# Sharing the clipping of the attention exponentials between the Vector engine and GpSimd in a raw-semaphore Flamingo block

A Trainium2 kernel in raw Bass, reviewed for correctness before it was run.

## The reference

~~~python
import numpy as np
import jax
import jax.numpy as jnp
def _softmax(x, axis=-1):
    return jax.nn.softmax(x, axis=axis)
def _gelu(x):
    return jax.nn.gelu(x, approximate=True)
def _silu(x):
    return jax.nn.silu(x)
def _sigmoid(x):
    return jax.nn.sigmoid(x)
def _layernorm(x, axis=-1, eps=1e-05):
    m = jnp.mean(x, axis=axis, keepdims=True)
    v = jnp.var(x, axis=axis, keepdims=True)
    return (x - m) / jnp.sqrt(v + eps)
def _scatter_add(tgt, idx, src, axis=0):
    return tgt.at[idx].add(src)
def _segment_sum(src, seg, n):
    return jax.ops.segment_sum(src, seg, n)
kernel_name = 'mk_flamingo_gated_d1_seqx_r8_f6076b'
def setup_inputs(seed: int=0):
    np.random.seed(seed)
    _w = jnp.asarray
    def _rec_inputs():
        import jax
        import jax.numpy as jnp
        _rk = jax.random.key(seed)
        x = -0.0003929 + 0.9999 * jax.random.normal(jax.random.fold_in(_rk, 1), (32, 100, 256), jnp.float32)
        _lenS = 100 - jax.random.randint(jax.random.fold_in(_rk, 7), (32,), 0, max(1, 100 // 4) + 1, jnp.int32)
        _lenS2 = 1444 - jax.random.randint(jax.random.fold_in(_rk, 8), (32,), 0, max(1, 1444 // 4) + 1, jnp.int32)
        _ctx_2048P = jax.random.normal(jax.random.fold_in(_rk, 11), (32, 16, 256), jnp.float32)
        _ctx_2048c = jax.random.dirichlet(jax.random.fold_in(_rk, 511), 0.3 * jnp.ones((16,), jnp.float32), (32, 1444))
        _ctx_2048t = jnp.einsum('bsk,bkd->bsd', _ctx_2048c, _ctx_2048P)
        _ctx_2048t = _ctx_2048t * jax.lax.rsqrt(jnp.mean(jnp.square(_ctx_2048t)) + 1e-12) * 0.953939
        ctx_2048 = -0.000514642 + 1.00011 * (_ctx_2048t + 0.3 * jax.random.normal(jax.random.fold_in(_rk, 611), (32, 1444, 256), jnp.float32))
        _validS = jnp.arange(100)[None, :] < _lenS[:, None]
        _validS2 = jnp.arange(1444)[None, :] < _lenS2[:, None]
        _causal = jnp.tril(jnp.ones((100, 100), dtype=bool))
        mask_BxS2_ik0 = jnp.where(jnp.broadcast_to(_validS2[:, :], (32, 1444)), 0, 1).astype(jnp.int32)
        _g = jax.random.normal(jax.random.fold_in(_rk, 9001), (2, 1), jnp.float32)
        _g = jnp.sign(_g) * jnp.maximum(jnp.abs(_g), 1.0) + (_g == 0) * 1.0
        g_xattn = _g[0]
        g_ffn = _g[1]
        return (x, ctx_2048, mask_BxS2_ik0, g_xattn, g_ffn)
    x, ctx_2048, mask_BxS2_ik0, g_xattn, g_ffn = _rec_inputs()
    def _L0_xattn_setup():
        import jax, jax.numpy as jnp
        import numpy as np
        import math
        H = 256
        NH = 16
        HD = H // NH
        EPS_LN = 1e-05
        RES_SCALE_MAX = 0.3
        def _nan_clean(x, lim=10000.0):
            return jnp.nan_to_num(x, nan=0.0, posinf=lim, neginf=-lim)
        key = jax.random.key(seed)
        ks = jax.random.split(key, 12)
        B, S, T = (4, 256, 32)
        std = 1.0 / math.sqrt(H)
        return {'hidden_states': jax.random.normal(ks[0], (B, S, H), jnp.float32), 'audio_tokens': jax.random.normal(ks[1], (B, T, H), jnp.float32), 'attention_mask': jax.random.randint(ks[2], (B, T), 0, 2, jnp.int32), 'Wq': jax.random.normal(ks[3], (H, H), jnp.float32) * std, 'bq': jnp.zeros((H,), jnp.float32), 'Wk': jax.random.normal(ks[4], (H, H), jnp.float32) * std, 'bk': jnp.zeros((H,), jnp.float32), 'Wv': jax.random.normal(ks[5], (H, H), jnp.float32) * std, 'bv': jnp.zeros((H,), jnp.float32), 'Wo': jax.random.normal(ks[6], (H, H), jnp.float32) * std, 'bo': jnp.zeros((H,), jnp.float32), 'ln_gamma': jnp.ones((H,), jnp.float32), 'ln_beta': jnp.zeros((H,), jnp.float32), 'residual_scale': jnp.float32(0.05)}
    _L0_xattn_all = _L0_xattn_setup()
    _L0_xattn_in = {k: v for k, v in _L0_xattn_all.items() if k in ('Wq', 'bq', 'Wk', 'bk', 'Wv', 'bv', 'Wo', 'bo', 'ln_gamma', 'ln_beta', 'residual_scale')}
    del _L0_xattn_all
    def _L0_ffn_setup():
        import jax, jax.numpy as jnp
        import numpy as np
        D_MODEL = 256
        HIDDEN = 704
        BATCH, SEQ = (4, 256)
        def _activation_quant(x):
            scale = 127.0 / jnp.clip(jnp.max(jnp.abs(x), axis=-1, keepdims=True), 1e-05, None)
            xq = jnp.clip(jnp.round(x * scale), -128.0, 127.0) / scale
            return x + jax.lax.stop_gradient(xq - x)
        def _weight_quant(w):
            scale = 1.0 / jnp.clip(jnp.mean(jnp.abs(w)), 1e-05, None)
            wq = jnp.clip(jnp.round(w * scale), -1.0, 1.0) / scale
            return w + jax.lax.stop_gradient(wq - w)
        def _bitlinear(x, w):
            return jnp.einsum('bsi,oi->bso', _activation_quant(x), _weight_quant(w))
        key = jax.random.key(seed)
        kx, k1, k2, k3 = jax.random.split(key, 4)
        x = jax.random.normal(kx, (BATCH, SEQ, D_MODEL), dtype=jnp.float32)
        w1 = jax.random.normal(k1, (HIDDEN, D_MODEL), dtype=jnp.float32) * 0.02
        w2 = jax.random.normal(k2, (HIDDEN, D_MODEL), dtype=jnp.float32) * 0.02
        w3 = jax.random.normal(k3, (D_MODEL, HIDDEN), dtype=jnp.float32) * 0.02
        return {'x': x, 'w1': w1, 'w2': w2, 'w3': w3}
    _L0_ffn_all = _L0_ffn_setup()
    _L0_ffn_in = {k: v for k, v in _L0_ffn_all.items() if k in ('w1', 'w2', 'w3')}
    del _L0_ffn_all
    return {'x': x, 'ctx_2048': ctx_2048, 'mask_BxS2_ik0': mask_BxS2_ik0, 'g_xattn': g_xattn, 'g_ffn': g_ffn, 'L0_xattn_Wq': _L0_xattn_in['Wq'], 'L0_xattn_bq': _L0_xattn_in['bq'], 'L0_xattn_Wk': _L0_xattn_in['Wk'], 'L0_xattn_bk': _L0_xattn_in['bk'], 'L0_xattn_Wv': _L0_xattn_in['Wv'], 'L0_xattn_bv': _L0_xattn_in['bv'], 'L0_xattn_Wo': _L0_xattn_in['Wo'], 'L0_xattn_bo': _L0_xattn_in['bo'], 'L0_xattn_ln_gamma': _L0_xattn_in['ln_gamma'], 'L0_xattn_ln_beta': _L0_xattn_in['ln_beta'], 'L0_xattn_residual_scale': _L0_xattn_in['residual_scale'], 'L0_ffn_w1': _L0_ffn_in['w1'], 'L0_ffn_w2': _L0_ffn_in['w2'], 'L0_ffn_w3': _L0_ffn_in['w3']}
def reference(x, ctx_2048, mask_BxS2_ik0, g_xattn, g_ffn, L0_xattn_Wq, L0_xattn_bq, L0_xattn_Wk, L0_xattn_bk, L0_xattn_Wv, L0_xattn_bv, L0_xattn_Wo, L0_xattn_bo, L0_xattn_ln_gamma, L0_xattn_ln_beta, L0_xattn_residual_scale, L0_ffn_w1, L0_ffn_w2, L0_ffn_w3):
    import jax
    import jax.numpy as jnp
    def _L0_xattn_ref(hidden_states, audio_tokens, attention_mask, Wq, bq, Wk, bk, Wv, bv, Wo, bo, ln_gamma, ln_beta, residual_scale):
        import jax, jax.numpy as jnp
        import numpy as np
        import math
        H = 256
        NH = 16
        HD = H // NH
        EPS_LN = 1e-05
        RES_SCALE_MAX = 0.3
        def _nan_clean(x, lim=10000.0):
            return jnp.nan_to_num(x, nan=0.0, posinf=lim, neginf=-lim)
        B, S, _ = hidden_states.shape
        T = audio_tokens.shape[1]
        hs = _nan_clean(hidden_states).astype(jnp.float32)
        at = _nan_clean(audio_tokens).astype(jnp.float32)
        def proj(x, W, b, L):
            y = x @ W.T + b
            return y.reshape(B, L, NH, HD).transpose(0, 2, 1, 3)
        q = _nan_clean(proj(hs, Wq, bq, S))
        k = _nan_clean(proj(at, Wk, bk, T))
        v = _nan_clean(proj(at, Wv, bv, T))
        scale = max(math.sqrt(HD), 1e-08)
        scores = jnp.einsum('bhsd,bhtd->bhst', q, k) / scale
        scores = jnp.clip(scores, -50.0, 50.0)
        scores = jnp.nan_to_num(scores, nan=0.0, posinf=50.0, neginf=-50.0)
        attend = (attention_mask.astype(jnp.float32) > 0.5)[:, None, None, :]
        scores = jnp.where(attend, scores, -10000.0)
        scores = jnp.clip(scores, -50.0, 50.0)
        probs = jax.nn.softmax(scores, axis=-1)
        probs = jnp.nan_to_num(probs, nan=0.0, posinf=1.0, neginf=0.0)
        probs = probs / (probs.sum(axis=-1, keepdims=True) + 1e-08)
        ctx = jnp.einsum('bhst,bhtd->bhsd', probs, v)
        ctx = ctx.transpose(0, 2, 1, 3).reshape(B, S, H)
        delta = _nan_clean(ctx @ Wo.T + bo)
        rs = jnp.clip(residual_scale, 0.0, RES_SCALE_MAX)
        delta = rs * delta
        mu = delta.mean(axis=-1, keepdims=True)
        var = jnp.mean((delta - mu) ** 2, axis=-1, keepdims=True)
        delta = (delta - mu) / jnp.sqrt(var + EPS_LN) * ln_gamma + ln_beta
        return delta
    def _L0_ffn_ref(x, w1, w2, w3):
        import jax, jax.numpy as jnp
        import numpy as np
        D_MODEL = 256
        HIDDEN = 704
        BATCH, SEQ = (4, 256)
        def _activation_quant(x):
            scale = 127.0 / jnp.clip(jnp.max(jnp.abs(x), axis=-1, keepdims=True), 1e-05, None)
            xq = jnp.clip(jnp.round(x * scale), -128.0, 127.0) / scale
            return x + jax.lax.stop_gradient(xq - x)
        def _weight_quant(w):
            scale = 1.0 / jnp.clip(jnp.mean(jnp.abs(w)), 1e-05, None)
            wq = jnp.clip(jnp.round(w * scale), -1.0, 1.0) / scale
            return w + jax.lax.stop_gradient(wq - w)
        def _bitlinear(x, w):
            return jnp.einsum('bsi,oi->bso', _activation_quant(x), _weight_quant(w))
        h = jax.nn.silu(_bitlinear(x, w1)) * _bitlinear(x, w2)
        return _bitlinear(h, w3)
    x = x + jnp.tanh(g_xattn[0]) * _L0_xattn_ref(_layernorm(x, axis=-1), ctx_2048, mask_BxS2_ik0, L0_xattn_Wq, L0_xattn_bq, L0_xattn_Wk, L0_xattn_bk, L0_xattn_Wv, L0_xattn_bv, L0_xattn_Wo, L0_xattn_bo, L0_xattn_ln_gamma, L0_xattn_ln_beta, L0_xattn_residual_scale)
    x = x + jnp.tanh(g_ffn[0]) * _L0_ffn_ref(_layernorm(x, axis=-1), L0_ffn_w1, L0_ffn_w2, L0_ffn_w3)
    return x
_drawn_inputs = setup_inputs
def setup_inputs(seed=0):
    import zlib
    import numpy as np
    out = dict(_drawn_inputs(seed))
    spreads = {'L0_xattn_bq': (0.0, 0.294),
     'L0_xattn_bk': (0.0, 0.8),
     'L0_xattn_bv': (0.0, 0.1),
     'L0_xattn_bo': (0.0, 0.1),
     'L0_xattn_ln_gamma': (1.0, 0.2),
     'L0_xattn_ln_beta': (0.0, 0.1)}
    factors = {'L0_ffn_w1': 8.0, 'L0_ffn_w2': 8.0, 'L0_ffn_w3': 8.0}
    for name, (base, spread) in spreads.items():
        noise = np.random.default_rng([zlib.crc32(name.encode()), seed]).standard_normal(out[name].shape)
        drawn = base * np.exp(spread * noise) if base else spread * noise
        out[name] = jnp.asarray(drawn.astype(out[name].dtype))
    for name, factor in factors.items():
        out[name] = (out[name] * factor).astype(out[name].dtype)
    return out
~~~

## The kernel before

This version passed the check below.

Parts that the change does not touch are left out, as marked.

~~~python
from contextlib import ExitStack
import math
import numpy as np
import concourse.bass as bass
from concourse import mybir
class Batch:
    def __init__(self, n, pair, par, base=0):
        self.n, self.pair, self.par, self.base = n, pair, par, base
        self.row = n - base
    def plus(self, d):
        return Batch(self.n + d, self.pair + (self.par + d) // 2, (self.par + d) % 2, self.base)
class Steps:
    def __init__(self, *names):
        self.names = names
    def after(self, batch, name):
        return batch.n * len(self.names) + (self.names.index(name) + 1)
    def after_row(self, batch, name):
        return batch.row * len(self.names) + (self.names.index(name) + 1)
def whole(n, base=0):
    return Batch(base + n, (base + n) // 2, n % 2, base)
def flamingo_block(nc, x, ctxT, maskT, g_xattn, g_ffn, wqT, bq, wkT, bk, wvT, bv, woT, bo,
                   gamma, beta, res_scale, w1T, w2T, w3T, out):
    f32, f32r = mybir.dt.float32, mybir.dt.float32r
    bf16, i32 = mybir.dt.bfloat16, mybir.dt.int32
    ALU, ACT, AX = mybir.AluOpType, mybir.ActivationFunctionType, mybir.AxisListType
    NB, S, H = x.shape
    T = ctxT.shape[2]
    F = w1T.shape[1]
    P = 128
    KT = H // P
    HD = 16
    QR = 32
    NQ = P // QR
    NG = NB * S // P
    RING = 2 * P
    NPR = KT * NQ
    PW = 2 * S
    NT = -(-T // P)
    TT = -(-T // NT)
    TL = [min(TT, T - n * TT) for n in range(NT)]
    NCH = 3
    TPC = NT // NCH
    CW = TPC * TT
    CL = [sum(TL[TPC * u:TPC * (u + 1)]) for u in range(NCH)]
    STEPS = 2
    SPB = 4
    SW = SPB * PW
    EW = NPR * PW
    NSC = 2
    NE = 6
    VISIT = 4
    NKS = 2
    LAG = 2
    ITEM = 4
    FH = F // 2
    FT = -(-F // P)
    FL = F - (FT - 1) * P
    EPS = 1e-5
    QMAX = 127.0
    MAGIC = 12582912.0
    CLIP = 50.0
    E_LO, E_HI = float(np.exp(-CLIP)), float(np.exp(CLIP))
    FMAX = float(np.finfo(np.float32).max)
    INF_TO = 10000.0
    PREPARED = [(0, 5), (0, 9), (1, 1)]
    assert NB * S % P == 0 and 2 * NT % NE == 0 and (STEPS * NT) % NSC == 0 and NB % 2 == 0 and NB >= 8
    assert all(c % 2 == 0 for c in CL) and STEPS * SW == EW
    es = ExitStack()
    with es:
        def sb(name, shape, dt=f32):
            return es.enter_context(nc.sbuf_tensor(name, shape, dt))
        def bank(name):
            return es.enter_context(nc.psum_tensor(name, [P, 512], f32))
        def sem(name):
            return es.enter_context(nc.semaphore(name))
# ... lines 76 to 114 left out
        v_sb = sb("v_sb", [TT, NT, NPR, 3, HD])
        hi_b = [sb(f"hi_b{i}", [TT, NT]) for i in range(2)]
        e_sb = [sb(f"e_sb{i}", [P, EW]) for i in range(NE)]
        zt, pT, oT = sb("zt", [P, KT, S]), sb("pT", [P, KT, S]), sb("oT", [P, KT, RING])
        zs = zt
# ... lines 120 to 131 left out
        y_out = sb("y_out", [P, H])
        wk = e_sb[4][:, 0:KT * H].rearrange("p (k n) -> p k n", k=KT)
        wv = e_sb[5][:, 0:KT * H].rearrange("p (k n) -> p k n", k=KT)
        bv_rep = dn_p[:, 0:KT * P].rearrange("p (k n) -> p k n", k=KT)
        gb_row, bo_row = e_sb[5][0:1, KT * H:KT * H + 2 * H], y_out[0:1, :]
        bv_row = dl[0:1, :]
        w1s = [th[:, :], gs[:, :]]
# ... lines 139 to 141 left out
        sc = [es.enter_context(nc.psum_tensor(f"sc{i}", [P, 2, 512], f32)) for i in range(NSC)]
# ... lines 143 to 145 left out
        mb16 = mb[:, :].bitcast(bf16)
        s_wk, s_wq, s_wv = sem("s_wk"), sem("s_wq"), sem("s_wv")
        s_bias, s_gates, s_rows = sem("s_bias"), sem("s_gates"), sem("s_rows")
        s_w, s_w3, s_mask = sem("s_w"), sem("s_w3"), sem("s_mask")
        s_setp, s_setv = sem("s_setp"), sem("s_setv")
        s_seta, s_sett = sem("s_seta"), sem("s_sett")
        waited, waited_pool, waited_sp = sem("waited"), sem("waited_pool"), sem("waited_sp")
        x_loaded = [sem(f"x_loaded{i}") for i in range(2)]
        c_loaded = [sem(f"c_loaded{i}") for i in range(2)]
        q_stacked = [sem(f"q_stacked{i}") for i in range(2)]
        k_stacked_last = sem("k_stacked_last")
        k_stacked = [sem(f"k_stacked{u}") for u in range(NCH)]
        stored = sem("stored")
        res_loaded = [sem(f"res_loaded{i}") for i in range(2)]
        pool_res, dve_att = sem("pool_res"), sem("dve_att")
        odd_known, care_known = sem("odd_known"), sem("care_known")
        care_c, care_k, care_v = sem("care_c"), sem("care_k"), sem("care_v")
        care_x, care_q, care_d, care_y = sem("care_x"), sem("care_q"), sem("care_d"), sem("care_y")
        sc_ready, exp_done = sem("sc_ready"), sem("exp_done")
        clip_done, pv_done = sem("clip_done"), sem("pv_done")
        pe_ctx, pe_x, pe_q, pe_post = sem("pe_ctx"), sem("pe_x"), sem("pe_q"), sem("pe_post")
        split_done, k_lo_done = sem("split_done"), sem("k_lo_done")
        k_hi_done, v_done, act_post = sem("k_hi_done"), sem("v_done"), sem("act_post")
        dve_x, dve_q, dve_post = sem("dve_x"), sem("dve_q"), sem("dve_post")
        act_x, act_q, result_done = sem("act_x"), sem("act_q"), sem("result_done")
        pool_x, pool_mask, pool_post = sem("pool_x"), sem("pool_mask"), sem("pool_post")
        CLEAN = ("gt", "lt", "pos", "nan", "put_gt", "put_lt")
        SPLIT = Steps(*(f"{p}{u}" for u in range(NCH) for p in ("hi", "lo")))
        CTX = Steps(*(f"{w}{u}{i}" for u in range(NCH) for w in ("k", "v") for i in range(2)))
        KE = Steps(*(f"{u}{o}" for u in range(NCH) for o in range(KT)))
        VE = Steps(*(f"{u}{i}" for u in range(NCH) for i in range(2)))
        TILE = Steps(*range(NT))
        SCORE = Steps(*range(NT * STEPS))
        X_V, Q_V = Steps("stats", "aggr", "var", "xn"), Steps("hi", "lo")
        Q_A = Steps(*(f"bd{k}{a}" for k in range(KT) for a in range(2)))
        A_V = Steps("p0", "z0", "p1", "z1", "zs", "rz", "oT")
        D_V = Steps("dl", "stats", "aggr", "var", "dg", "x1", "stats2", "aggr2",
                    "var2", "x2n", "amax", "ainv", "as", "round", "x2q",
                    "ha0", "hb0", "ha1", "hb1", "hmax", "hinv", "hs", "hround", "hq", "cy")
        D_P = Steps("r", "rstd2", "ct", "cu")
        D_T = Steps("delta", "x2T", "g0", "u0", "g1", "u1", "hT", "y")
        D_A = Steps("x2T", "t0", "g0", "u0", "t1", "g1", "u1", "hT")
        pieces = [slice(a, min(a + H, CW)) for a in range(0, CW, H)]
        GUARD_C = Steps(*(f"{u}{k}{i}{c}" for u in range(NCH) for k in range(KT) for i in range(len(pieces))
                          for c in CLEAN))
        GUARD_K = Steps(*(f"{u}{o}{i}{c}" for u in range(NCH) for o in range(KT) for i in range(len(pieces))
                          for c in ("sum", *CLEAN, "hi", "lo")))
        GUARD_V = Steps(*(f"{n}{a}{c}" for n in range(NT) for a in range(2) for c in ("sum", *CLEAN, "less")))
        GUARD_X = Steps("norm", *CLEAN)
        GUARD_Q = Steps(*(f"{k}{c}" for k in range(KT) for c in CLEAN))
        GUARD_D = Steps("sum", *CLEAN)
        GUARD_Y = Steps("y", "nan")
        SETP = {name: i + 1 for i, name in enumerate(("zero", "fill", "identf", "identb", "rest"))}
        SETA = {name: i + 1 for i, name in enumerate(("tanh", "bvb0", "bvb1", "wv_hi", "abs0", "abs1", "abs2", "abs3",
                                                      "abs4", "abs5"))}
        def c_slot(b, u):
            g = b.plus(u)
            before = 3 * b.pair + (3 * b.par + u) // 2
            return g.par, before
        def e_slot(b, n):
            return (NT * b.par + n) % NE
        def stacked_count(b, u):
            own = b.base or isinstance(b.n, int) and b.n == NB - 1
            return 16 * 3 * NQ * (b.n + 1) - (16 * 3 * (NQ - NQ // 2) if own and u == NCH - 1 else 0)
        def asked(b):
            return (b.row + 1) // 2 + 1 + (NB // 2 + 1 if b.base else 0)
        def half_of(b):
            return slice(0, S) if b.row % 2 else slice(S, 2 * S)
        def full_group(b):
            g = S * (b.row + 1) // P - 1
            if b.row < 0 or g < S * b.row // P:
                return None
            return whole(g, NG if b.base else 0)
        def res_count(g):
            return 16 * (g.row // 2 + 1 + ((NG + 1 - g.row % 2) // 2 if g.base else 0))
        def ring(row, count):
            start = row % RING
            first = min(count, RING - start)
            return [(0, slice(start, start + first))] + ([(first, slice(0, count - first))] if first < count else [])
        x_rows, out_rows = x.rearrange("b s h -> (b s) h"), out.rearrange("b s h -> (b s) h")
        def st_slot(b, u):
            return (NCH * b.par + u) % NKS
        SETV = {}
        def setup_names():
# ... lines 230 to 233 left out
            for i, n in enumerate(names):
                SETV[n] = i + 1
            return names
        setup = setup_names()
        block = es.enter_context(nc.Block())
# ... lines 239 to 245 left out
        def _(sp):
            def load_x(b):
                sp.dma_start(x_in[b.par][:, :], x[bass.ds(b.row, 1), :, :].rearrange("o s h -> (o s) h")
                             ).then_inc(x_loaded[b.par], 16)
            def load_c(b, u):
                slot, _n = c_slot(b, u)
# ... lines 252 to 254 left out
            def stack_k(b, u, quads=range(NQ)):
                slot, _n = c_slot(b, u)
                sp.wait_ge(k_lo_done, KE.after(b, f"{u}{KT - 1}"))
                if not (isinstance(b.n, int) and b.n == 0 and u < NKS):
                    ob, ou = (b, u - NKS) if u >= NKS else (b.plus(-1), u - NKS + NCH)
                    if b.base:
                        sp.sem_inc(waited_sp, 1)
                    sp.wait_ge(sc_ready, SCORE.after(ob, STEPS * TPC * (ou + 1) - 1))
                for j in quads:
                    for part, src in enumerate((k_hi, k_hi, k_lo)):
# ... lines 265 to 270 left out
            def load_res(g):
                if g.row >= 2:
                    sp.wait_ge(dve_post, D_V.after(g.plus(-2), "x1"))
                elif g.base:
                    sp.wait_ge(dve_post, D_V.after(whole(NG - 1), "x1"))
                sp.dma_start(x_res[g.par][:, :], x_rows[P * g.row:P * (g.row + 1), :]).then_inc(res_loaded[g.par], 16)
            load_x(whole(0))
            sp.dma_start(wk, wkT.rearrange("(k p) n -> p k n", p=P)).then_inc(s_wk, 16)
# ... lines 279 to 283 left out
            def load_mask():
                sp.wait_ge(s_setp, SETP["zero"])
                sp.dma_start(m_in[:, 0:NT - 1, :], maskT[0:(NT - 1) * TT, :].rearrange("(n p) b -> p n b", p=TT)
                             ).then_inc(s_mask, 16)
                sp.dma_start(m_in[0:TL[-1], NT - 1, :], maskT[(NT - 1) * TT:T, :]).then_inc(s_mask, 16)
            def load_first_weights():
                for k in range(KT):
# ... lines 291 to 323 left out
            def passes(base):
# ... lines 325 to 334 left out
                load_x(whole(2, base))
                stack_k(whole(0, base), 0, range(NQ) if base else range(NQ // 2))
                sp.wait_ge(split_done, SPLIT.after(whole(0, base), "lo1"))
                load_c(whole(1, base), 0)
# ... lines 339 to 342 left out
                batch(whole(NB - 2, base), True, True, False)
                batch(whole(NB - 1, base), True, False, False, range(NQ) if base else range(NQ // 2))
                last = full_group(whole(NB - 1, base))
                store(last.plus(-1))
# ... lines 347 to 349 left out
            again(sp, passes)
        @block.gpsimd
        def _(pool):
            nc.gpsimd.memset(hi_all[:, NT - 1, :], 0.0)
            nc.gpsimd.memset(w3s[:, (FT - 1) * H:FT * H], 0.0).then_inc(s_setp, 1)
            nc.gpsimd.memset(identf[:, :], 0.0)
            nc.gpsimd.memset(identb[:, :], 0.0)
            nc.gpsimd.memset(ones[:, :], 1.0)
            nc.gpsimd.memset(minus_half[:, :], -0.5).then_inc(s_setp, 1)
            pool.wait_ge(s_setp, SETP["fill"])
            for m in (identf, identb):
                nc.gpsimd.affine_select(out=m[:, :], in_=m[:, :], compare_op=ALU.not_equal, fill=1.0, base=0,
                                        pattern=[[-1, P]], channel_multiplier=1).then_inc(s_setp, 1)
            nc.gpsimd.memset(v_sb[:, :, :, 1:2, :], 1.0 + 1e-8)
            nc.gpsimd.memset(hq[:, F:FT * P], 0.0)
            nc.gpsimd.memset(watch[:, :, :], 0.0).then_inc(s_setp, 1)
            def alone():
                pool.sem_inc(waited_pool, 1)
            def mask_of(b):
                pool.wait_ge(s_setv, SETV["hi_all"])
                if b.n >= 2:
                    pool.wait_ge(clip_done, TILE.after(b.plus(-2), NT - 1))
                nc.gpsimd.tensor_copy(hi_b[b.par][:, :],
                                      hi_all[:, :, bass.ds(b.row, 1)].rearrange("p n o -> p (n o)")
                                      ).then_inc(pool_mask, 1)
            def x_rstd_of(b):
                pool.wait_ge(dve_x, X_V.after(b, "var"))
                nc.gpsimd.tensor_tensor(x_rstd[:, :], x_ve[:, :], minus_half[0:S, :], ALU.pow).then_inc(pool_x, 1)
            def residual(g):
                pool.wait_ge(res_loaded[g.par], res_count(g))
                if not g.base and g.row == 0:
                    pool.wait_ge(s_setv, SETV["beta"])
                alone()
                nc.gpsimd.tensor_tensor(x_res[g.par][:, :], x_res[g.par][:, :], beta_t[:, :], ALU.add
                                        ).then_inc(pool_res, 1)
            def delta_rstd(b):
                pool.wait_ge(dve_post, D_V.after(b, "var"))
                nc.gpsimd.tensor_tensor(d_r[:, :], d_ve[:, :], minus_half[:, :], ALU.pow).then_inc(pool_post, 1)
            def x1_rstd(b):
                pool.wait_ge(dve_post, D_V.after(b, "var2"))
                nc.gpsimd.tensor_tensor(d_rstd[:, :], d_ve[:, :], minus_half[:, :], ALU.pow).then_inc(pool_post, 1)
            def ffn_factors(b):
                pool.wait_ge(dve_post, D_V.after(b, "ainv"))
                nc.gpsimd.tensor_tensor(tiny[:, 4:5], tiny[:, 3:4], k_tanh[:, :], ALU.mult).then_inc(pool_post, 1)
                pool.wait_ge(pool_post, D_P.after(b, "ct"))
                alone()
                nc.gpsimd.tensor_scalar(tiny[:, 5:6], tiny[:, 4:5], tiny[:, 3:4], wmean[:, 1:2], ALU.mult, ALU.mult
                                        ).then_inc(pool_post, 1)
            def stack_q(b):
                pool.wait_ge(dve_q, Q_V.after(b, "lo"))
                alone()
                for j in range(NQ):
                    for part, src in enumerate((bd_hi, bd_lo, bd_hi)):
                        nc.gpsimd.dma_start(
                            q_st[b.par][QR * part:QR * (part + 1), j, :, :].bitcast(f32),
                            src[QR * j:QR * (j + 1), :, :, :].rearrange("p k a s -> p k (a s)").bitcast(f32)
                        ).then_inc(q_stacked[b.par], 16)
            def stack_last(b):
                slot, _n = c_slot(b, NCH - 1)
                pool.wait_ge(k_lo_done, KE.after(b, f"{NCH - 1}{KT - 1}"))
                alone()
                pool.wait_ge(sc_ready, SCORE.after(b, STEPS * TPC * (NCH - NKS) - 1))
                for j in range(NQ // 2, NQ):
                    for part, src in enumerate((k_hi, k_hi, k_lo)):
                        nc.gpsimd.dma_start(
                            k_st[st_slot(b, NCH - 1)][QR * part:QR * (part + 1), j, :, 0:CL[-1]].bitcast(f32),
                            src[slot][QR * j:QR * (j + 1), :, 0:CL[-1]].bitcast(f32)
                        ).then_inc(k_stacked_last, 16)
            def batch(b, nxt, nxt2=True):
                gd = full_group(b.plus(-1))
                for n in range(NT):
                    if n == 3:
                        if nxt:
                            mask_of(b.plus(1))
                        if gd:
                            delta_rstd(gd)
                        if not nxt and not b.base:
                            stack_last(b)
                    if n == 4 and gd:
                        x1_rstd(gd)
                    if n == 5 and gd:
                        ffn_factors(gd)
                    if n == 8 and nxt:
                        stack_q(b.plus(1))
                    if n == 11 and full_group(b):
                        residual(full_group(b))
                    if n == 11 and nxt2 and b.row + 3 < NB:
                        x_rstd_of(b.plus(3))
            def passes(base):
                if base:
                    nc.gpsimd.memset(big_pos, INF_TO)
                    nc.gpsimd.memset(big_neg, -INF_TO).then_inc(care_known, 1)
                x_rstd_of(whole(0, base))
                stack_q(whole(0, base))
# ... lines 444 to 454 left out
            passes(0)
            again(pool, passes)
        @block.scalar
        def _(act):
# ... lines 459 to 485 left out
            def magnitudes(i):
                if i < 4:
                    act.wait_ge(s_w, 16 * 4)
                else:
                    act.wait_ge(s_w3, 16 * 2)
                if i >= 4:
                    act.wait_ge(s_seta, SETA[f"abs{2 * i - 7}"])
                nc.scalar.activation(unused[i], weights[i], ACT.Abs, accum_out=wabs[:, i:i + 1]).then_inc(s_seta, 1)
            def exps(b, n, k):
                q = n * STEPS + k
                act.wait_ge(sc_ready, SCORE.after(b, q))
                if k == 0 and not (isinstance(b.n, int) and b.n == 0 and n < NE):
                    act.wait_ge(pv_done, TILE.after(b, n) - NE)
                nc.scalar.activation(e_sb[e_slot(b, n)][0:TL[n], k * SW:(k + 1) * SW].rearrange("p (o c) -> p o c", o=2),
                                     sc[q % NSC][0:TL[n], :, 0:2 * PW],
                                     ACT.Exp, scale=HD ** -0.5).then_inc(exp_done, 1)
            def k_head(b, u, o):
                slot, n = c_slot(b, u)
                act.wait_ge(pe_ctx, CTX.after(b, f"k{u}{o}"))
                if not (isinstance(b.n, int) and 3 * b.n + u < 2):
                    pu = (u - 2) % NCH
                    pb = b if u == 2 else b.plus(-1)
                    act.wait_ge(k_stacked[pu], stacked_count(pb, pu))
                nc.scalar.activation(k_hi[slot][:, o, 0:CL[u]], cb[o][:, 0:CL[u]], ACT.Identity,
                                     bias=bk_c[:, o:o + 1]).then_inc(k_hi_done, 1)
            def v_out(b, u, i):
                n = TPC * u + 2 * i
                act.wait_ge(pe_ctx, CTX.after(b, f"v{u}{i}"))
                if not (isinstance(b.n, int) and b.n < 1):
                    act.wait_ge(pv_done, TILE.after(b.plus(-1), n + 1))
                if TL[n] == TL[n + 1]:
                    nc.scalar.activation(v_sb[0:TL[n], n:n + 2, :, 0:3:2, :].rearrange("p n q a d -> p (n q) a d"),
                                         cb[i][0:TL[n], :].rearrange("p (q a d) -> p q a d", a=2, d=HD), ACT.Copy
                                         ).then_inc(v_done, 1)
                else:
                    nc.scalar.activation(v_sb[0:TL[n], n, :, 0:3:2, :],
                                         cb[i][0:TL[n], 0:H].rearrange("p (q a d) -> p q a d", a=2, d=HD), ACT.Copy)
                    nc.scalar.activation(v_sb[0:TL[n + 1], n + 1, :, 0:3:2, :],
                                         cb[i][0:TL[n + 1], H:2 * H].rearrange("p (q a d) -> p q a d", a=2, d=HD),
                                         ACT.Copy).then_inc(v_done, 1)
# ... lines 526 to 619 left out
        def _(dve):
# ... lines 621 to 626 left out
            V = nc.vector
            def alone():
                dve.sem_inc(waited, 1)
            def guard(t, signal, steps, b, step):
                rows_, w = t.shape[0], math.prod(t.shape[1:])
                def shaped(g):
                    g = g[0:rows_, 0:w]
                    return g.rearrange("p (q d) -> p q d", d=HD) if len(t.shape) == 3 else g
                gt, lt, pos = shaped(g_gt), shaped(g_lt), shaped(g_pos)
                def wait(name):
                    dve.wait_ge(signal, steps.after_row(b, step + name))
                V.tensor_scalar(gt, t, FMAX, None, ALU.is_gt).then_inc(signal, 1)
                V.tensor_scalar(lt, t, -FMAX, None, ALU.is_lt).then_inc(signal, 1)
                V.tensor_scalar(pos, t, 0.0, None, ALU.max).then_inc(signal, 1)
                wait("pos")
                V.scalar_tensor_tensor(t, t, 0.0, pos, ALU.min, ALU.add).then_inc(signal, 1)
                wait("nan")
                alone()
                V.copy_predicated(t, gt, shaped(big_pos)).then_inc(signal, 1)
                wait("put_gt")
                alone()
                V.copy_predicated(t, lt, shaped(big_neg)).then_inc(signal, 1)
                wait("put_lt")
            def v_guard(b, u, i):
                dve.wait_ge(v_done, VE.after(b, f"{u}{i}"))
                for n in (TPC * u + 2 * i, TPC * u + 2 * i + 1):
                    for a in range(2):
                        t = v_sb[0:TL[n], n, :, 2 * a, :]
                        bias = bv_t[0:TL[n], :].rearrange("p (q a d) -> p q a d", a=2, d=HD)[:, :, a, :]
                        V.tensor_tensor(t, t, bias, ALU.add).then_inc(care_v, 1)
                        dve.wait_ge(care_v, GUARD_V.after_row(b, f"{n}{a}sum"))
                        guard(t, care_v, GUARD_V, b, f"{n}{a}")
                        V.tensor_tensor(t, t, bias, ALU.subtract).then_inc(care_v, 1)
            def split_head(b, u):
# ... lines 661 to 663 left out
                if not (isinstance(b.n, int) and 3 * b.n + u < 2):
                    pu, pb = (u - 2) % NCH, (b if u == 2 else b.plus(-1))
                    dve.wait_ge(pe_ctx, CTX.after(pb, f"v{pu}1"))
                if b.base:
                    for k in range(KT):
                        for i, p in enumerate(pieces):
                            guard(c_in[slot][:, k, p.start:min(p.stop, w)], care_c, GUARD_C, b, f"{u}{k}{i}")
                V.tensor_copy(c_hi[slot][:, :, 0:w], c_in[slot][:, :, 0:w]).then_inc(split_done, 1)
            def split_rest(b, u):
# ... lines 673 to 677 left out
            def watched(b, i, rows_=P):
                return watch[0:rows_, bass.ds(b.row, 1), i:i + 1].rearrange("p b i -> p (b i)")
            def k_rest(b, u, o):
                slot, n = c_slot(b, u)
                w = CL[u]
                dve.wait_ge(k_hi_done, KE.after(b, f"{u}{o}"))
                if b.base:
                    for i, p in enumerate(pieces):
                        cols = slice(p.start, min(p.stop, w))
                        t = g_k[:, 0:cols.stop - cols.start]
                        hi, lo = k_hi[slot][:, o, cols], k_lo[slot][:, o, cols]
                        V.tensor_scalar(t, cb[o][:, cols], bk_c[:, o:o + 1], None, ALU.add).then_inc(care_k, 1)
                        dve.wait_ge(care_k, GUARD_K.after_row(b, f"{u}{o}{i}sum"))
                        guard(t, care_k, GUARD_K, b, f"{u}{o}{i}")
                        V.tensor_copy(hi, t).then_inc(care_k, 1)
                        dve.wait_ge(care_k, GUARD_K.after_row(b, f"{u}{o}{i}hi"))
                        V.tensor_tensor(lo, t, hi.bitcast(f32), ALU.subtract).then_inc(care_k, 1)
                        dve.wait_ge(care_k, GUARD_K.after_row(b, f"{u}{o}{i}lo"))
                    dve.sem_inc(k_lo_done, 1)
                    return
                V.scalar_tensor_tensor(k_lo[slot][:, o, 0:w], cb[o][:, 0:w], bk_c[:, o:o + 1],
                                       k_hi[slot][:, o, 0:w].bitcast(f32), ALU.add, ALU.subtract,
                                       accum_out=watched(b, KT * u + o)).then_inc(k_lo_done, 1)
            def clip(b, n):
                dve.wait_ge(exp_done, SCORE.after(b, STEPS * (n + 1) - 1))
                if n == 0:
                    dve.wait_ge(pool_mask, b.n + 1)
                e = e_sb[e_slot(b, n)][0:TL[n], :]
                V.tensor_scalar(e, e, E_LO, hi_b[b.par][0:TL[n], n:n + 1], ALU.max, ALU.min).then_inc(clip_done, 1)
            def xv(ins):
                ins.then_inc(dve_x, 1)
            def qv(ins):
                ins.then_inc(dve_q, 1)
            def x_wait(b, name):
                dve.wait_ge(dve_x, X_V.after(b, name))
            def x_stats(b):
                xi = x_in[b.par]
                dve.wait_ge(x_loaded[b.par], 16 * (b.pair + 1))
                xv(V.bn_stats(stat[:, :], xi[:, :]))
            def x_aggr(b):
                x_wait(b, "stats")
                alone()
                xv(V.bn_aggr(mv[:, :], stat[:, :]))
                x_wait(b, "aggr")
                xv(V.tensor_scalar(x_ve[:, :], mv[:, 1:2], EPS, None, ALU.add))
            def x_norm(b):
                dve.wait_ge(pool_x, b.n + 1)
                if b.n:
                    dve.wait_ge(pe_x, b.n)
                norm = V.tensor_scalar(xn[:, :], x_in[b.par][:, :], mv[:, 0:1], x_rstd[:, :], ALU.subtract, ALU.mult)
                if b.base:
                    norm.then_inc(care_x, 1)
                    dve.wait_ge(care_x, GUARD_X.after_row(b, "norm"))
                    guard(xn[:, :], care_x, GUARD_X, b, "")
                    dve.sem_inc(dve_x, 1)
                else:
                    xv(norm)
            def q_head(b):
                dve.wait_ge(act_q, Q_A.after(b, "bd11"))
                if not (isinstance(b.n, int) and b.n < 1):
                    pb = b.plus(-1)
                    dve.wait_ge(q_stacked[pb.par], 16 * 3 * NQ * (pb.pair + 1))
                if b.base:
                    for k in range(KT):
                        guard(bd[:, k, :, :].rearrange("p a s -> p (a s)"), care_q, GUARD_Q, b, f"{k}")
                qv(V.tensor_copy(bd_hi[:, :, :, :], bd[:, :, :, :]))
            def q_rest(b):
                dve.wait_ge(dve_q, Q_V.after(b, "hi"))
                lo, q, hi = (t[:, :, :, :].rearrange("p k a s -> p (k a s)") for t in (bd_lo, bd, bd_hi))
                if b.base:
                    qv(V.tensor_tensor(lo, q, hi.bitcast(f32), ALU.subtract))
                else:
                    qv(V.scalar_tensor_tensor(lo, q, 0.0, hi.bitcast(f32), ALU.add, ALU.subtract,
                                              accum_out=watched(b, KT * NCH)))
# ... lines 752 to 759 left out
            def attention_read(b):
                dve.wait_ge(pv_done, TILE.after(b, NT - 1))
                v = pvb[:, 0:KT * PW].rearrange("p (k a s) -> p k a s", k=KT, a=2)
                own = (("p", pT, 0), ("z", zt, 1))
# ... lines 764 to 769 left out
            def sums_inverse(b):
                a_wait(b, "z1")
                alone()
                av(V.stream_shuffle(zs[:, :, :], zt[:, :, :], [(d + HD) % QR for d in range(QR)]))
                a_wait(b, "zs")
# ... lines 775 to 781 left out
            def delta_out(b):
                dve.wait_ge(pe_post, D_T.after(b, "delta"))
                if b.base:
# ... lines 785 to 787 left out
                    dve.sem_inc(dve_post, 1)
                else:
                    dv(V.scalar_tensor_tensor(dl[:, :], mb[:, 0:H], 0.0, bo_t[:, :], ALU.add, ALU.add,
                                              accum_out=watched(b, KT * NCH + 1)))
# ... lines 792 to 794 left out
            def delta_aggr(b):
                d_wait(b, "stats")
                alone()
                dv(V.bn_aggr(dmv[:, :], dstat[:, :]))
                d_wait(b, "aggr")
                alone()
                dv(V.tensor_scalar(d_ve[:, :], dmv[:, 1:2], scal[:, 3:4], EPS, ALU.mult, ALU.add))
            def delta_gamma(b):
# ... lines 803 to 1019 left out
            def w3_high():
                sw("w3b")
                sv("w3c", V.tensor_scalar(w3q[:, :, :].rearrange("p k n -> p (k n)"), w3s, 1.0, None, ALU.min))
            def passes(base):
                if base:
# ... lines 1025 to 1051 left out
                batch(e, False, True, False)
                clip(e, NT - 1)
                last = full_group(e)
                for step in (h_scale, h_round, h_quant):
# ... lines 1056 to 1085 left out
        def _(pe):
            T_ = nc.tensor
# ... lines 1088 to 1102 left out
            def scores(b, n, k):
                q = n * STEPS + k
                if k == 0 and n % TPC == 0:
                    pe.wait_ge(k_stacked[n // TPC], stacked_count(b, n // TPC))
                    if not b.base and b.row == NB - 1 and n // TPC == NCH - 1:
                        pe.wait_ge(k_stacked_last, 16 * 3 * (NQ - NQ // 2))
                    if n == 0:
                        pe.wait_ge(q_stacked[b.par], 16 * 3 * NQ * (b.pair + 1))
                if not (isinstance(b.n, int) and b.n == 0 and q < NSC):
                    pe.wait_ge(exp_done, SCORE.after(b, q) - NSC)
                t0 = (n % TPC) * TT
                for e in range(SPB):
                    pr = SPB * k + e
                    last = T_.matmul(sc[q % NSC][0:TL[n], e // 2, (e % 2) * PW:(e % 2 + 1) * PW],
                                     k_st[st_slot(b, n // TPC)][:, pr % NQ, pr // NQ, t0:t0 + TL[n]],
                                     q_st[b.par][:, pr % NQ, pr // NQ, :], start=True, stop=True)
                last.then_inc(sc_ready, 1)
            def pv(b, n, half, first_batch=False):
                if half == 0:
                    pe.wait_ge(clip_done, TILE.after(b, n))
                    if n % 2 == 0:
                        pe.wait_ge(v_done, VE.after(b, f"{n // TPC}{(n % TPC) // 2}"))
                        if b.base:
                            pe.wait_ge(care_v, GUARD_V.after_row(b, f"{n + 1}1less"))
                    if n == 0 and not first_batch:
                        pe.wait_ge(dve_att, A_V.after(b.plus(-1), "z1"))
                e = e_sb[e_slot(b, n)]
                for a in range(2):
                    for j in range(NQ):
                        pr = half * NQ + j
                        col = half * PW + a * S
                        last = T_.matmul(pvb[QR * j:QR * (j + 1), col:col + S],
                                         v_sb[0:TL[n], n, pr, a:a + 2, :].rearrange("p x d -> p (x d)"),
                                         e[0:TL[n], pr * PW + a * S:pr * PW + (a + 1) * S],
                                         start=(n == 0 and half == 0 and a == 0), stop=(n == NT - 1),
                                         skip_group_check=True)
                if half == 1:
                    last.then_inc(pv_done, 1)
            def k_item(b, u, o, half):
                slot, n = c_slot(b, u)
                w = CL[u]
                if half == 0:
                    if o == 0:
                        pe.wait_ge(split_done, SPLIT.after(b, f"lo{u}"))
                    if not (isinstance(b.n, int) and b.n == 0 and u == 0):
                        pb, pu = (b, u - 1) if u else (b.plus(-1), NCH - 1)
                        pe.wait_ge(v_done, VE.after(pb, f"{pu}{o}"))
                parts = [(wk_hi, c_hi), (wk_hi, c_lo), (wk_lo, c_hi)]
# ... lines 1151 to 1157 left out
            def v_item(b, u, i, half):
# ... lines 1159 to 1164 left out
                for k in range(KT):
                    for a, (ct, wt) in enumerate(parts):
                        last = T_.matmul(cb[i][0:TL[n], half * H:(half + 1) * H], ct[slot][:, k, t0:t0 + TL[n]],
                                         wt[:, k, :], start=(k == 0 and a == 0), stop=(k == KT - 1 and a == 2))
                if half == 1:
                    last.then_inc(pe_ctx, 1)
            def ctx_item(b, w, half):
                u, r = divmod(w, 4)
                if r < 2:
                    k_item(b, u, r, half)
                else:
                    v_item(b, u, r - 2, half)
            def side_free(user, older):
# ... lines 1178 to 1189 left out
            def x_query(b, more):
                pe.wait_ge(act_x, b.n + (2 if more else 1))
                cols = slice(0, PW) if more else half_of(b)
                for o in range(KT):
                    for k in range(KT):
# ... lines 1195 to 1210 left out
            def up(b, i, second, bank=None):
# ... lines 1212 to 1215 left out
                elif i == 0:
                    pe.wait_ge(act_post, D_A.after(b, "x2T"))
                else:
                    pe.wait_ge(act_post, D_A.after(b, "u0"))
                if not b.base and b.row == 0 and not (second or i):
                    pe.wait_ge(s_setv, SETV["w2c1"])
                c0 = second * F + i * FH
                for k in range(KT):
                    last = T_.matmul((mb if bank is None else bank)[:, 0:FH], x2T[:, k, :], w12q[:, k, c0:c0 + FH],
                                     start=k == 0, stop=k == KT - 1)
                last.then_inc(pe_post, 1)
# ... lines 1227 to 1347 left out
_INS = ['x', 'ctxT', 'maskT', 'g_xattn', 'g_ffn', 'wqT', 'bq', 'wkT', 'bk', 'wvT', 'bv', 'woT', 'bo',
# ... lines 1349 to 1362 left out
def kernel(**inputs):
# ... lines 1364 to 1368 left out
    args = [nc.dram_tensor(f"in_{n}", arrays[n].shape, _mybir.dt.from_np(arrays[n].dtype), kind="ExternalInput").ap()
            for n in _INS]
    args.append(nc.dram_tensor("out_0", arrays["x"].shape, _mybir.dt.float32, kind="ExternalOutput").ap())
# ... lines 1372 to 1375 left out
~~~

## The change

The change takes load off the Vector engine by giving every fourth context tile's clip (tiles 2, 6 and 10 of twelve) to GpSimd, which runs the same max/min in place on `e_sb`. A new semaphore `pool_clip` counts GpSimd's clips, and `clipped(b, n)` counts the Vector engine's remaining nine per batch. The probability-times-value matmuls wait on whichever semaphore belongs to their tile, and the mask copy waits on the new Vector count.

~~~diff
--- before.py
+++ after.py
@@ -161,15 +161,16 @@
         odd_known, care_known = sem("odd_known"), sem("care_known")
         care_c, care_k, care_v = sem("care_c"), sem("care_k"), sem("care_v")
         care_x, care_q, care_d, care_y = sem("care_x"), sem("care_q"), sem("care_d"), sem("care_y")
         sc_ready, exp_done = sem("sc_ready"), sem("exp_done")
-        clip_done, pv_done = sem("clip_done"), sem("pv_done")
+        clip_done, pool_clip, pv_done = sem("clip_done"), sem("pool_clip"), sem("pv_done")
         pe_ctx, pe_x, pe_q, pe_post = sem("pe_ctx"), sem("pe_x"), sem("pe_q"), sem("pe_post")
         split_done, k_lo_done = sem("split_done"), sem("k_lo_done")
         k_hi_done, v_done, act_post = sem("k_hi_done"), sem("v_done"), sem("act_post")
         dve_x, dve_q, dve_post = sem("dve_x"), sem("dve_q"), sem("dve_post")
         act_x, act_q, result_done = sem("act_x"), sem("act_q"), sem("result_done")
         pool_x, pool_mask, pool_post = sem("pool_x"), sem("pool_mask"), sem("pool_post")
+        POOL_CLIPS = 3
         CLEAN = ("gt", "lt", "pos", "nan", "put_gt", "put_lt")
         SPLIT = Steps(*(f"{p}{u}" for u in range(NCH) for p in ("hi", "lo")))
         CTX = Steps(*(f"{w}{u}{i}" for u in range(NCH) for w in ("k", "v") for i in range(2)))
         KE = Steps(*(f"{u}{o}" for u in range(NCH) for o in range(KT)))
@@ -206,8 +207,12 @@
             return (NT * b.par + n) % NE
         def stacked_count(b, u):
             own = b.base or isinstance(b.n, int) and b.n == NB - 1
             return 16 * 3 * NQ * (b.n + 1) - (16 * 3 * (NQ - NQ // 2) if own and u == NCH - 1 else 0)
+        def by_pool(n):
+            return n % VISIT == 2
+        def clipped(b, n):
+            return (NT - POOL_CLIPS) * b.n + n + 1 - (n + VISIT - 2) // VISIT
         def asked(b):
             return (b.row + 1) // 2 + 1 + (NB // 2 + 1 if b.base else 0)
         def half_of(b):
             return slice(0, S) if b.row % 2 else slice(S, 2 * S)
@@ -367,12 +372,17 @@
                 pool.sem_inc(waited_pool, 1)
             def mask_of(b):
                 pool.wait_ge(s_setv, SETV["hi_all"])
                 if b.n >= 2:
-                    pool.wait_ge(clip_done, TILE.after(b.plus(-2), NT - 1))
+                    pool.wait_ge(clip_done, clipped(b.plus(-2), NT - 1))
                 nc.gpsimd.tensor_copy(hi_b[b.par][:, :],
                                       hi_all[:, :, bass.ds(b.row, 1)].rearrange("p n o -> p (n o)")
                                       ).then_inc(pool_mask, 1)
+            def clip(b, n):
+                pool.wait_ge(exp_done, SCORE.after(b, STEPS * (n + 1) - 1))
+                e = e_sb[e_slot(b, n)][0:TL[n], :]
+                alone()
+                nc.gpsimd.tensor_scalar(e, e, E_LO, hi_b[b.par][0:TL[n], n:n + 1], ALU.max, ALU.min).then_inc(pool_clip, 1)
             def x_rstd_of(b):
                 pool.wait_ge(dve_x, X_V.after(b, "var"))
                 nc.gpsimd.tensor_tensor(x_rstd[:, :], x_ve[:, :], minus_half[0:S, :], ALU.pow).then_inc(pool_x, 1)
             def residual(g):
@@ -417,8 +427,11 @@
                         ).then_inc(k_stacked_last, 16)
             def batch(b, nxt, nxt2=True):
                 gd = full_group(b.plus(-1))
                 for n in range(NT):
+                    if n and by_pool(n - 1):
+                        pool.wait_ge(pool_mask, b.n + 1)
+                        clip(b, n - 1)
                     if n == 3:
                         if nxt:
                             mask_of(b.plus(1))
                         if gd:
@@ -698,8 +711,10 @@
                 V.scalar_tensor_tensor(k_lo[slot][:, o, 0:w], cb[o][:, 0:w], bk_c[:, o:o + 1],
                                        k_hi[slot][:, o, 0:w].bitcast(f32), ALU.add, ALU.subtract,
                                        accum_out=watched(b, KT * u + o)).then_inc(k_lo_done, 1)
             def clip(b, n):
+                if by_pool(n):
+                    return
                 dve.wait_ge(exp_done, SCORE.after(b, STEPS * (n + 1) - 1))
                 if n == 0:
                     dve.wait_ge(pool_mask, b.n + 1)
                 e = e_sb[e_slot(b, n)][0:TL[n], :]
@@ -1118,9 +1133,12 @@
                                      q_st[b.par][:, pr % NQ, pr // NQ, :], start=True, stop=True)
                 last.then_inc(sc_ready, 1)
             def pv(b, n, half, first_batch=False):
                 if half == 0:
-                    pe.wait_ge(clip_done, TILE.after(b, n))
+                    if by_pool(n):
+                        pe.wait_ge(pool_clip, POOL_CLIPS * b.n + n // VISIT + 1)
+                    else:
+                        pe.wait_ge(clip_done, clipped(b, n))
                     if n % 2 == 0:
                         pe.wait_ge(v_done, VE.after(b, f"{n // TPC}{(n % TPC) // 2}"))
                         if b.base:
                             pe.wait_ge(care_v, GUARD_V.after_row(b, f"{n + 1}1less"))
~~~

## The check

The check is the build for the chip, then a run in the instruction-level simulator with its race detector on. The run must end, and the outputs must be finite and agree with the reference within bounds. The ways it can end:

A. it passes
B. a data race: two accesses to the same memory (SBUF, PSUM or DRAM) that nothing orders, a PSUM bank conflict among them
C. a semaphore race: a wait that different increments can meet, or an increment or clear that is not ordered with a wait and can change what the wait sees
D. deadlock or hang: instructions wait on each other for ever, whether the build finds the cycle, the simulator stops, or the run times out
E. NaN or inf turns up in an output or on the way
F. wrong values: finite, but they differ from the reference by more than the check allows
G. a read of memory that was never written or still holds another tile's data, or an access out of bounds
H. the build refuses the kernel: no space, an operand or instruction that the hardware rules do not allow, or a check of the builder such as low-precision accumulation
I. the chip stops the program with an error

## The review, before the run

The sizes are NT = 12, TT = 121, NE = 6, VISIT = 4, STEPS = 2 and LAG = 2. `by_pool` is true for n = 2, 6 and 10, so `POOL_CLIPS = 3` is right.

**Counts.** `clipped` within a batch gives 1, 2, 2, 3, 4, 5, 5, 6, 7, 8, 8, 9 for n = 0 to 11. The Vector engine increments `clip_done` nine times per batch, so the next batch starts at 9·b.n. For GpSimd, `POOL_CLIPS * b.n + n // VISIT + 1` gives 1, 2, 3 at n = 2, 6, 10. Each semaphore has one incrementing engine, in program order. In the second pass b.n continues past the first pass, and both formulas follow it.

**`e_sb` slots.** ACT writes both halves. GpSimd waits for `SCORE.after(b, STEPS * (n + 1) - 1)`, which is 24·b.n + 2n + 2, so both halves are done. PE waits on `pool_clip` before half 0, and half 1 follows in order. ACT reuses the slot after `pv_done` for tile n − 6, which implies GpSimd's clip of it. This is safe.

**`hi_b`, read after write.** GpSimd writes it in `mask_of` and waits `pool.wait_ge(pool_mask, b.n + 1)` before each clip. That is the completion wait between Pool instructions that the Trainium skill's "GPSIMD Engine Reference" asks for across cores. The Vector engine's own wait at n = 0 remains, and tile 0 is not a GpSimd tile.

**`hi_b`, write after read.** `mask_of(b)` overwrites the half read by batch b − 2. The Vector reads are covered by `clipped(b.plus(-2), NT - 1)`, which is 9·(b.n − 1). GpSimd's read in clip (b − 2, 10) is not covered directly by that wait.

It is ordered indirectly. `mask_of(b)` runs in batch b − 1 at n == 3, after GpSimd's clip of (b − 1, 2). That clip waits for exponentials of scores which PE issues after `pv(b-2, 10)`, and that matmul waited on `pool_clip`. The two accesses are also on one engine and the same partitions.

**Deadlock.** GpSimd is in order, so its other work can now hold up a clip.
- Clip (b, 2) precedes `delta_rstd`. It needs exponentials of tile 2, which need no Vector clip of their own batch.
- Clip (b, 6) follows `ffn_factors`, which waits for "ainv". With a lag of two, PE first needs that clip around its tile 8. The Vector engine can therefore run through clip 8 before it stalls, well beyond the matching visit 5.
- In the last batch `stack_last` stands before clip 6. It waits for the scores of tile 3 and for chunk 2's K, both needed before the scores of tile 8, so there is no cycle.
- Clip (b, 10) follows `stack_q(b+1)`, which `scores(b+1, 0)` needs in any case.
- `x_rstd_of(b+3)` at n == 11 precedes the next batch's clip 2. That is harmless unless the Vector statistics for that row come later than about visit 5 of the next batch.

**Lost indirect ordering.** The Vector engine no longer waits for the exponentials of tiles 2, 6 and 10, and PE no longer learns of Vector progress at those tiles. Visible hand-offs carry their own waits: `dve_att`, `pe_ctx`, `pe_x`, `split_done`, `v_done`, `k_stacked`. The `q_st` overwrite leans on Vector clips through `dve_q`. Any clip from tile 11 of the earlier batch onward suffices there, and such clips remain. Setup staging in `e_sb[4]` and `e_sb[5]` was the other suspicion. Its consumers feed PE before the affected scores, as far as the code shows.

**Operation and shapes.** `tensor_scalar` with an immediate and a [P, 1] float32 pointer matches the Vector form. GpSimd already runs `tensor_scalar` with pointer scalars. Operands are SBUF float32 on 121 partitions; no PSUM is touched, which the skill's PSUM page forbids to GpSimd. Max and min yield the same bits. One extra semaphore is affordable. `alone()` only increments a sink.

**Least trust.** GpSimd's order of work around the first batch deserves the least. Its prologue is partly unseen, and a late `x_rstd_of(2)` would now hold up clip (0, 2).

Chances: A 82%, B 6%, C 1%, D 6%, E 1%, F 1%, G 1%, H 2%, I 0%.

Forecast: A

## The result

The version passed the check. It also gave the right result on a Trainium2 chip.

## Which parts matter

Each of these was run through the same check:

- the change without its part at lines 702 to 1122 (from `dve.wait_ge(exp_done, SCORE.after(b, STEPS * (n + 1) - 1))`) of the kernel before: failed with a data race ("RaceCondition: Single-core race (core 0) / READ(e_sb2) without proper synchronization with prior op WRITE(e_sb2) which is DVE instruction #47, but this READ is only synchronized with DVE instructions through #43. / Prior Instruction I-13842 : DVE TensorScalarPtr wait:S[exp_done]>=6 out=[dt.float32@e_sb2_set:[[1600, 121], [1, 1600]]] in=[dt.float32@e_sb2_set:[[1600, 121], [1, 1600]], 0.00000000000000000000019287498479639178, dt.float32@hi_b0_set+2:[[12, 121], [1, 1]]] op0=AluOpType.max reverse0=False op1=AluOpType.min reverse1=False apply_transpose=False ")

## Why

**Two engines, one tile.** The Vector engine's `clip` now starts with `if by_pool(n):` and `return`. GpSimd's `clip` runs at n = 3, 7 and 11 of its batch loop, through `if n and by_pool(n - 1):`. Tiles 2, 6 and 10 are therefore clipped once, by GpSimd, and the other nine once, by the Vector engine.

The run without the part at lines 702 to 1122 shows what this split is worth. There the Vector engine still clips every tile and PE still waits on the old count. The check reported "RaceCondition: Single-core race (core 0) / READ(e_sb2) without proper synchronization with prior op WRITE(e_sb2)".

The prior instruction waits on exp_done>=6 and uses `hi_b0_set+2`. `SCORE.after(b, STEPS * (n + 1) - 1)` is 24·b.n + 2n + 2, which is 6 for batch 0 and n = 2. `e_slot` also gives 2 there, so the write is the Vector clip of tile 2.

The message does not name the reader's engine. PE in that variant waits for `TILE.after(b, n)`, which is 3, exactly that clip's own increment. GpSimd's clip waits only on `pool_mask` and `exp_done`, so it is very probably the unordered reader.

**`e_sb` handed to PE.** PE waits for GpSimd's progress through `pe.wait_ge(pool_clip, POOL_CLIPS * b.n + n // VISIT + 1)`, giving 1, 2, 3 within a batch. Only GpSimd increments `pool_clip`, in that order. With the old wait kept in `pv` alone, tile 2 would wait for three Vector clips. The third is tile 3's and says nothing about GpSimd's write (not run).

**The Vector count.** `clipped(b, n)` gives 1, 2, 2, 3, 4, 5, 5, 6, 7, 8, 8, 9, plus 9 per earlier batch. All old users of `clip_done` that are printed were renumbered, `mask_of` included.

Had `mask_of` kept `TILE.after(b.plus(-2), NT - 1)`, `mask_of(5)` would wait for 48. The Vector engine reaches 45 by the end of batch 4. Its next clip, tile 0 of batch 5, waits on `pool_mask` for that very `mask_of(5)`, so both would stop there at the latest (not run).

**`hi_b`.** Before GpSimd reads it, `pool.wait_ge(pool_mask, b.n + 1)` waits for GpSimd's own copy to complete. The Vector clip at tile 0 keeps the same wait. `mask_of(b)` waits for the Vector reads of batch b − 2. GpSimd's last read of that batch comes earlier in its own queue, and, if PE's loop follows `LAG = 2` as the review reads it, before the PE work that feeds clip (b − 1, 2).

**Progress of GpSimd.** Its queue is in order, so each clip stands behind earlier duties such as `ffn_factors` and `stack_last`. The passing run shows that no cycle arises on the path that it executed.

**Not settled.** The PE and Vector batch loops are left out, so the indirect orderings through `LAG = 2` rest on the passing run and not on printed lines. The one partial run removes the Vector return and the PE wait together. It does not test `mask_of`'s new count or the `pool_mask` wait separately.

## On a chip

The version also gave the right result on a Trainium2 chip, so a wrong value there is not an open matter for the run shown. A simulator pass alone might leave open how the eight GpSimd cores overlap consecutive instructions; the Trainium skill's GPSIMD Engine Reference asks for a semaphore wait where another core's partitions are read, and the code has one on `pool_mask`, although the copy and the clip both start at partition 0 of `hi_b`, so each core reads partitions that it wrote itself. Whether the shift of work gains time is shown by nothing here; by the skill's SBUF page, of a Vector operation in a two-port mode and a GpSimd operation the one that starts second blocks until the first ends.

## The review in hindsight

The forecast of A was right. The deciding step was the count: `clipped` written out as 1, 2, 2, 3, 4, 5, 5, 6, 7, 8, 8, 9 and `pool_clip` as 1, 2, 3, together with "Each semaphore has one incrementing engine, in program order." That closes the hand-off to PE and the carry from batch to batch.

The partial run supports the weight the review gave to `e_sb`. Leaving the Vector clip and the PE wait as they were produced a race on slot 2 at once.

The review also found that the `mask_of` wait does not directly cover GpSimd's own read of `hi_b`, and did not stop there. It traced the order through clip (b − 1, 2) and PE, and noted that both accesses are on one engine and the same partitions.

The section on lost indirect ordering ends with "as far as the code shows". That is a fair limit, because the setup code and the loops it depends on are left out, and the 6% each for B and D is in keeping with it.

## What to carry to other kernels

When part of a loop's work moves to another engine, check that the old engine skips exactly those trips and that the consumer waits on the new engine's semaphore for them; the partial run reported a race where two engines updated one tile in place with no wait between them, even though both compute the same clip. Recount every other wait on the old semaphore, since it now rises by fewer per batch. Where a GpSimd instruction reads what an earlier one wrote on another core's partitions, look for a wait on the producer's completion, as the GPSIMD Engine Reference asks.
